# A change to a kernel

A Trainium2 kernel in raw Bass. Each change is traced through the code before it is run; then its result is given, and at the end why.

## The inputs

From the reference program:

~~~python
kernel_name = 'mk_adaln_d1_jaxref_r8_2fb08e'
~~~

The reference program's inputs, by name, type and shape:

~~~text
L0_attn_x: float32 [8, 1024, 128]
L0_attn_enc_q: float32 [8, 128, 16]
L0_attn_enc_v: float32 [8, 128, 16]
L0_attn_metric_w1: float32 [128, 64]
L0_attn_metric_b1: float32 [64]
L0_attn_metric_w2: float32 [64, 128]
L0_attn_metric_b2: float32 [128]
L0_attn_base_metric: float32 [8, 16]
L0_attn_hebb_U: float32 [8, 16, 4]
L0_attn_hebb_V: float32 [8, 4, 16]
L0_attn_decoder: float32 [128, 128]
L0_ffn_Wr: float32 [8, 128]
L0_ffn_A: float32 [8, 64, 128]
L0_ffn_Bw: float32 [8, 128, 64]
L0_c: float32 [8, 128]
L0_wmod: float32 [128, 768]
~~~

## The kernel

This version passes the check below. Parts that the changes do not touch are left out, as marked.

~~~python
from contextlib import ExitStack
import numpy as np
import concourse.bass as bass
from concourse import mybir
ALU = mybir.AluOpType
ACT = mybir.ActivationFunctionType
F32 = mybir.dt.float32
BF16 = mybir.dt.bfloat16
AX_X = mybir.AxisListType.X
P = 128
NB, T, D = 8, 1024, 128
NH, HD = 8, 16
WIN, TOPK = 64, 32
RANK = 4
NE, ER = 8, 64
NR, NG = 4, 2
TP = T + WIN
CH = P
NCH = NB * T // CH
CPB = T // CH
HALF = 512
VD = HD + 1
SW = 3 * WIN + 2 * HD
BIG = 1e30
GONE = -1e4
EPS_LN = 1e-5
GATE2 = 0.2 * 0.2
C_ID = 0
C_MASK = C_ID + P
C_UNF = C_MASK + SW
C_ROW = C_UNF + 2 * WIN
C_SELN = C_ROW + 3
C_SELQ = C_SELN + NG * NH
C_SELE = C_SELQ + NR * HD
C_BLK = C_SELE + HD
C_EXP = C_BLK + NG * NR
C_END = C_EXP + NE * ER
def constants():
    c = np.zeros((P, C_END), np.float32)
    c[:, C_ID:C_ID + P] = np.eye(P, dtype=np.float32)
    i = (np.arange(P) % WIN)[:, None]
    late = (np.arange(P) >= WIN)[:, None]
    j = np.arange(WIN)[None, :]
    own = np.where(j > i, BIG, np.where(j == i, -BIG, 0.0))
    before = np.where(j > i, 0.0, BIG)
    none = np.zeros_like(own)
    first, middle, last = np.where(late, none, before), np.where(late, before, own), np.where(late, own, none)
    c[:, C_MASK:C_MASK + 3 * WIN] = np.concatenate([first, middle, last], 1)
    c[:, C_UNF:C_UNF + 2 * WIN] = np.concatenate([np.where(late, middle, first), np.where(late, last, middle)], 1) <= 0
    e = np.arange(P) % 32
    r = np.arange(P) // 32
    c[:, C_ROW] = np.where(e < HD, -2.0, 0.0)
    c[:, C_ROW + 1] = e == HD + 1
    c[:, C_ROW + 2] = (e == HD) | (e == HD + 1)
    for p in range(P):
        if e[p] < HD:
            for g in range(NG):
                c[p, C_SELN + g * NH + NG * r[p] + g] = -0.5
            c[p, C_SELQ + r[p] * HD + e[p]] = 1.0
            c[p, C_SELE + e[p]] = 1.0
    for h in range(NH):
        c[h * RANK:(h + 1) * RANK, C_BLK + (h % NG) * NR + h // NG] = 1.0
    for x in range(NE):
        c[x, C_EXP + x * ER:C_EXP + (x + 1) * ER] = 1.0
    return c
def adaln_block(nc, x, encq, encv, w1, b1, w2, b2, base, hebu, hebv, dec, wr, amat, bmat, cin, wmod, consts, out):
    ctx = ExitStack()
    def sb(name, shape, dt=F32):
        return ctx.enter_context(nc.sbuf_tensor(name, shape, dt))
    def sem(name):
        return ctx.enter_context(nc.semaphore(name))
    with ctx:
        con = sb("con", [P, C_END])
        encq_sb = sb("encq_sb", [P, NG, P])
        encv_sb = sb("encv_sb", [P, P])
        w1_sb = sb("w1_sb", [P, NG, 64])
        b1_sb = sb("b1_sb", [64, 1])
        w2_sb = sb("w2_sb", [64, NG, P])
        b2_sb = sb("b2_sb", [P, NG])
        base_sb = sb("base_sb", [P, NG])
        hebu_sb = sb("hebu_sb", [NH * RANK, HD])
        hebv_sb = sb("hebv_sb", [NH * RANK, HD])
        dec_sb = sb("dec_sb", [P, D])
        wr_sb = sb("wr_sb", [P, NE])
        a_sb = sb("a_sb", [P, 4, D])
        b_sb = sb("b_sb", [P, 4, D])
        c_sb = sb("c_sb", [P, NB])
        wmod_sb = sb("wmod_sb", [P, 6 * D])
        x0_sb = sb("x0_sb", [NB, D])
        ident = con[:, C_ID:C_ID + P]
        seln = con[:, C_SELN:C_SELN + NG * NH].rearrange("p (g h) -> p g h", g=NG)
        unf = con[:, C_UNF:C_UNF + 2 * WIN].rearrange("p (v j) -> p v j", v=2)
        ident_bf = sb("ident_bf", [P, P], BF16)
        mask_bf = sb("mask_bf", [P, SW], BF16)
        bias = sb("bias", [P, 4])
        hT_all = sb("hT_all", [P, NB * TP])
        qT_all = sb("qT_all", [P, NG, NB * TP])
        dec_b = sb("dec_b", [P, NB, D])
        g_b = sb("g_b", [P, NB, D])
        selheb = sb("selheb", [P, NG, 2, NR * HD])
        aS = sb("aS", [P, NG, NB])
        modT = sb("modT", [P, 6, NB])
        ec = sb("ec", [P, NB])
        sil = sb("sil", [P, NB])
        modn = sb("modn", [NB, 6 * D])
        gn = sb("gn", [NB, 2, D])
        gsgn = sb("gsgn", [NB, 2, D])
        gabs = sb("gabs", [NB, 2, D])
        udiag = sb("udiag", [NH * RANK, NG, NR, 32])
        vdiag = sb("vdiag", [NH * RANK, NG, NR, HD])
        key = sb("key", [P, 2, NH * WIN])
        big = sb("big", [P, 2, 2, NH * CH])
        xp = big[:, 0].rearrange("p s (u c d) -> p (s u) c d", u=2, c=4)
        xn = key[:].rearrange("p h (c d) -> p h c d", c=4)
        st_p = sb("st_p", [P, 4, 4, 6])
        mv_p = sb("mv_p", [P, 4, 4, 2])
        rs_p = sb("rs_p", [P, 4, 4])
        qsum = sb("qsum", [P, NG, 2, NB])
        qsum8 = sb("qsum8", [P, NG, NB])
        sig = sb("sig", [P, NG, NB])
        h1 = sb("h1", [64, NB])
        sp = sb("sp", [P, 8, NG * NB])
        z8 = sb("z8", [NB, 9, P])
        s8 = sb("s8", [NB, 24, 8])
        o0T = sb("o0T", [P, NB])
        h0T = sb("h0T", [P, NB])
        gateT = sb("gateT", [NE, NB])
        mI = sb("mI", [P, 4, D])
        gate_er = sb("gate_er", [P, 4, NB])
        bsc = big[:].rearrange("p a s (b d) -> p (a s) b d", b=NB)
        hst = sb("hst", [P, 2, 3 * WIN])
        tst = sb("tst", [P, 2, NG, CH])
        sst = sb("sst", [P, 2, NG, SW])
        sqs = sb("sqs", [P, 2, NG, 3 * WIN])
        nst = sb("nst", [NH, 2, 3 * WIN])
        work = sb("work", [P, 2, NH * WIN])
        m8 = sb("m8", [P, NH, 8])
        wun = big[:, 0].rearrange("p s (h j) -> p s h j", h=NH)
        wts = big[:, 1].rearrange("p s (h t) -> p s h t", h=NH)
        vst = sb("vst", [P, 4, NH, 2, VD])
        qh = sb("qh", [P, 4, NH, 2 * HD])
        cst = sb("cst", [P, 2, NH, VD])
        den = sb("den", [P, 2, NH])
        rden = sb("rden", [P, 2, NH])
        selm = sb("selm", [P, 2, NG, NH])
        n2 = sb("n2", [P, 4, NH])
        n2g = sb("n2g", [P, 4, NH])
        lnn = sb("lnn", [P, NH])
        rnn = sb("rnn", [P, 2, NH])
        gat = sb("gat", [P, 4, NH])
        hsc = sb("hsc", [P, NH])
        t1 = sb("t1", [P, NH * HD])
        t2 = sb("t2", [P, NH * HD])
        osp = sb("osp", [P, 2, NH * HD])
        oT = sb("oT", [P, 2, CH])
        xs = sb("xs", [P, 4, D])
        x2 = sb("x2", [P, 2, D])
        st_c = sb("st_c", [P, 6])
        mv_c = sb("mv_c", [P, 2, 2])
        lv_c = sb("lv_c", [P, 1])
        nm_c = sb("nm_c", [P, 1])
        nb_c = sb("nb_c", [P, 1])
        rs_c = sb("rs_c", [P, 2])
        n_c = sb("n_c", [P, 2, D])
        h2T = sb("h2T", [P, 2, CH])
        yo = sb("yo", [P, 2, D])
        psD = ctx.enter_context(nc.psum_tensor("psD", [P, 4, 512], F32))
        psW = ctx.enter_context(nc.psum_tensor("psW", [P, 2, 512], F32))
        psC = ctx.enter_context(nc.psum_tensor("psC", [P, 512], F32))
        psX = ctx.enter_context(nc.psum_tensor("psX", [P, 512], F32))
        pH = psD[:].rearrange("p r (g x) -> p (r g) x", g=NG)
        pQH = pH[:, :, 3 * WIN:SW]
        pV = psW[:, 1, 0:2 * P].rearrange("p (v x) -> p v x", v=2)
        pC = psC[:, 0:NH * 2 * VD]
        pO = psX[:, 2 * P:3 * P]
        pAtt = psX[:, 3 * P:4 * P]
        pN2 = psX[:, 0:P]
        pY = psX[:, P:2 * P]
        pN = psW[0:NH, 0, 0:3 * WIN]
        pNN = psW[:, 0, 3 * WIN:3 * WIN + NH]
        con_in = sem("con_in")
        c_in = sem("c_in")
        wq_in = sem("wq_in")
        wts_in = sem("wts_in")
        bias_set = sem("bias_set")
        bf_set = sem("bf_set")
        ec_ready = sem("ec_ready")
        sil_ready = sem("sil_ready")
        pmod_ready = sem("pmod_ready")
        modT_ready = sem("modT_ready")
        modn_ready = sem("modn_ready")
        dve_chain = sem("dve_chain")
        pool_chain = sem("pool_chain")
        gates_n_ready = sem("gates_n_ready")
        pgate_ready = sem("pgate_ready")
        gaw_ready = sem("gaw_ready")
        decb_ready = sem("decb_ready")
        diag_ready = sem("diag_ready")
        pheb_ready = sem("pheb_ready")
        selheb_ready = sem("selheb_ready")
        xp_in = [sem(f"xp_in{i}") for i in range(4)]
        mv_ready = sem("mv_ready")
        lnv_p = sem("lnv_p")
        rs_ready = sem("rs_ready")
        st_ready = sem("st_ready")
        xn_ready = sem("xn_ready")
        pT_ready = sem("pT_ready")
        hT_ready = sem("hT_ready")
        pq_ready = sem("pq_ready")
        q_ready = sem("q_ready")
        qsum8_ready = sem("qsum8_ready")
        pads_ready = sem("pads_ready")
        sig_ready = sem("sig_ready")
        pm1_ready = sem("pm1_ready")
        h1_ready = sem("h1_ready")
        pm2_ready = sem("pm2_ready")
        z_ready = sem("z_ready")
        sp_act = sem("sp_act")
        sp_dve = sem("sp_dve")
        aS_ready = sem("aS_ready")
        p0_ready = sem("p0_ready")
        r0_act = sem("r0_act")
        r0_dve = sem("r0_dve")
        r0_pe = sem("r0_pe")
        gb_free = sem("gb_free")
        bsc_ready = sem("bsc_ready")
        pG_ready = sem("pG_ready")
        gatew_ready = sem("gatew_ready")
        gb_ready = sem("gb_ready")
        ones_set = sem("ones_set")
        waits_alone = sem("waits_alone")
        opnd_ready = sem("opnd_ready")
        s_ready = sem("s_ready")
        pn_ready = sem("pn_ready")
        nst_ready = sem("nst_ready")
        rows_in = [sem("rows_in0"), sem("rows_in1")]
        dist_ready = sem("dist_ready")
        v_ready = sem("v_ready")
        outer_ready = sem("outer_ready")
        d2_ready = sem("d2_ready")
        ln_done = sem("ln_done")
        key_ready = sem("key_ready")
        vst_ready = sem("vst_ready")
        qhs_ready = sem("qhs_ready")
        picked = sem("picked")
        square_done = sem("square_done")
        wsel_ready = sem("wsel_ready")
        w_ready = sem("w_ready")
        wt_ready = sem("wt_ready")
        wts_ready = sem("wts_ready")
        c_ready = sem("c_ready")
        cst_ready = sem("cst_ready")
        den_done = sem("den_done")
        rden_ready = sem("rden_ready")
        nm_done = sem("nm_done")
        nb_done = sem("nb_done")
        rs_done = sem("rs_done")
        n2_ready = sem("n2_ready")
        n2g_ready = sem("n2g_ready")
        lnn_done = sem("lnn_done")
        rnn_ready = sem("rnn_ready")
        mix_step = sem("mix_step")
        osp_ready = sem("osp_ready")
        po_ready = sem("po_ready")
        oT_ready = sem("oT_ready")
        att_ready = sem("att_ready")
        xs_in = [sem(f"xs_in{i}") for i in range(4)]
        x2_ready = sem("x2_ready")
        stc_ready = sem("stc_ready")
        mvc_ready = sem("mvc_ready")
        lnc_done = sem("lnc_done")
        nc_ready = sem("nc_ready")
        pn2_ready = sem("pn2_ready")
        h2T_ready = sem("h2T_ready")
        y_ready = sem("y_ready")
        yo_ready = sem("yo_ready")
        out_in = [sem("out_in0"), sem("out_in1")]
        def need(eng, s, value):
            if isinstance(value, int) and value <= 0:
                return
            eng.wait_ge(s, value)
        def wait_alone(eng, s, value):
            if isinstance(value, int) and value <= 0:
                return
            eng.wait_ge(s, value)
            if not isinstance(value, int):
                eng.sem_inc(waits_alone, 1)
        ROWS_IN = 16 * (1 + NR + NG + NG)
        FIRST, LAST = -3, NCH + 2
        LOOP0, LOOP1, UNROLL = 5, 58, 4
        def steps(eng, step, routing=None):
            for i in range(FIRST, LOOP0):
                if routing and i <= 1:
                    routing(i)
                step(i, i % UNROLL)
            with eng.Fori(LOOP0, LOOP1, UNROLL) as i0:
                for u in range(UNROLL):
                    step(i0 + u, (LOOP0 + u) % UNROLL)
            for i in range(LOOP1 + UNROLL - 1, LAST + 1):
                step(i, i % UNROLL)
        def there(i, off):
            return not isinstance(i, int) or 0 <= i + off < NCH
        def column(k):
            return k * CH + (k // CPB) * WIN
        block = ctx.enter_context(nc.Block())
        @block.sync
        def _(sync):
            xh = x.rearrange("(n c p) d -> p n c d", c=4, p=P)
            for n in range(2):
                sync.dma_start(xp[:, n], xh[:, n]).then_inc(xp_in[n], 16)
            sync.dma_start(c_sb[:], cin).then_inc(c_in, 16)
            sync.dma_start(wmod_sb[:], wmod).then_inc(c_in, 16)
            sync.dma_start(con[:], consts).then_inc(con_in, 16)
            sync.dma_start(encq_sb[:], encq).then_inc(wq_in, 16)
            for n in range(2, 4):
                sync.dma_start(xp[:, n], xh[:, n]).then_inc(xp_in[n], 16)
            for dst, src in ((encv_sb, encv), (w1_sb, w1), (b1_sb, b1), (w2_sb, w2), (b2_sb, b2), (base_sb, base),
                             (hebu_sb, hebu), (hebv_sb, hebv), (dec_sb, dec), (wr_sb, wr), (a_sb, amat), (b_sb, bmat)):
                sync.dma_start(dst[:], src).then_inc(wts_in, 16)
            sync.dma_start(x0_sb[:], x.rearrange("(b t) d -> b t d", b=NB)[:, 0, :]).then_inc(wts_in, 16)
            with sync.Fori(4, 2 * NB - 3, 4) as n0:
                for u in range(4):
                    sync.wait_ge(xn_ready, n0 - 3 + u)
                    sync.dma_start(xp[:, u], xh[:, bass.ds(n0 + u, 1)].squeeze(1)).then_inc(xp_in[u], 16)
            xc = x.rearrange("(n p) d -> p n d", p=P)
            oc = out.rearrange("(n p) d -> p n d", p=P)
            def step(i, ph):
                k = i - 3
                if there(i, -3):
                    s = (ph - 3) % 2
                    sync.wait_ge(yo_ready, k + 1)
                    sync.dma_start(oc[:, bass.ds(k, 1)].squeeze(1), yo[:, s]).then_inc(out_in[s], 16)
                k, s = i + 3, (ph + 3) % 2
                if there(i, 3):
                    c0 = column(k)
                    need(sync, dist_ready, k - 1)
                    sync.dma_start(hst[:, s], hT_all[:, bass.ds(c0, 3 * WIN)]).then_inc(rows_in[s], 16)
                    for r in range(NR):
                        rows = slice(32 * r, 32 * r + HD + 1)
                        sync.dma_start(tst[rows, s], qT_all[rows, :, bass.ds(c0 + WIN, CH)]).then_inc(rows_in[s], 16)
                    sync.wait_ge(nst_ready, k + 1)
                    for g in range(NG):
                        sync.dma_start(sst[HD:P:32, s, g, 0:3 * WIN], nst[g:NH:NG, s]).then_inc(rows_in[s], 16)
                    for g in range(NG):
                        sync.dma_start(tst[HD + 1:P:32, s, g], nst[g:NH:NG, s, WIN:3 * WIN]).then_inc(rows_in[s], 16)
                k = i + 1
                if there(i, 1):
                    need(sync, att_ready, k - 3)
                    sync.dma_start(xs[:, (ph + 1) % 4], xc[:, bass.ds(k, 1)].squeeze(1)).then_inc(xs_in[(ph + 1) % 4], 16)
# ... lines 350 to 357 left out
        def _(pool):
            links = [0]
            def link(ins):
                links[0] += 1
                ins.then_inc(pool_chain, 1)
                pool.wait_ge(pool_chain, links[0])
# ... lines 364 to 366 left out
            for s in range(4):
                nc.gpsimd.memset(vst[:, s, :, :, HD:VD], 1.0).then_inc(ones_set, 1)
            pool.wait_ge(con_in, 16)
            nc.gpsimd.tensor_copy(sst[:, :, :, 3 * WIN:3 * WIN + HD].rearrange("p s g e -> p (s g) e"),
                                  con[:, C_SELE:C_SELE + HD].unsqueeze(1).broadcast_to([P, 2 * NG, HD])).then_inc(ones_set, 1)
            nc.gpsimd.tensor_copy(ident_bf[:], ident).then_inc(bf_set, 1)
            nc.gpsimd.tensor_copy(mask_bf[:], con[:, C_MASK:C_MASK + SW]).then_inc(bf_set, 1)
            pool.wait_ge(wts_in, 16 * 13)
            pool.wait_ge(ones_set, 1)
            hk = NH * RANK
            for g in range(NG):
                blk = con[0:hk, C_BLK + g * NR:C_BLK + (g + 1) * NR].unsqueeze(2).broadcast_to([hk, NR, HD])
                for dst, src in ((udiag[:, g, :, 0:HD], hebu_sb), (vdiag[:, g], hebv_sb)):
                    nc.gpsimd.tensor_tensor(dst, src[:].unsqueeze(1).broadcast_to([hk, NR, HD]), blk,
                                            ALU.mult).then_inc(diag_ready, 1)
            with pool.Fori(0, NB) as b:
                c0 = b * TP
                pool.wait_ge(hT_ready, 2 * b + 1)
                nc.gpsimd.tensor_copy(hT_all[:, bass.ds(c0, WIN)],
                                      hT_all[:, bass.ds(c0 + WIN, 1)].broadcast_to([P, WIN])).then_inc(pads_ready, 1)
                pool.wait_ge(q_ready, 4 * b + 2)
                nc.gpsimd.tensor_copy(qT_all[:, :, bass.ds(c0, WIN)],
                                      qT_all[:, :, bass.ds(c0 + WIN, 1)].broadcast_to([P, NG, WIN])).then_inc(pads_ready, 1)
            pool.wait_ge(pads_ready, 2 * NB)
            pool.wait_ge(q_ready, 4 * NB)
            def step(i, ph):
                k, s, s4 = i - 2, ph % 2, (ph - 2) % 4
                if there(i, -2):
                    q, hb = qh[:, s4, :, 0:HD], qh[:, s4, :, HD:2 * HD]
                    h3 = "p (h e) -> p h e"
                    pool.wait_ge(rnn_ready, k + 1)
                    nc.gpsimd.tensor_tensor(hsc[:], gat[:, s4], rnn[:, s], ALU.mult).then_inc(mix_step, 1)
                    pool.wait_ge(cst_ready, 2 * (k + 1))
                    nc.gpsimd.tensor_tensor(t1[:].rearrange(h3, h=NH), cst[:, s, :, 0:HD], q, ALU.mult).then_inc(mix_step, 1)
                    pool.wait_ge(mix_step, 5 * k + 1)
                    nc.gpsimd.tensor_tensor(t2[:].rearrange(h3, h=NH), hb, hsc[:].unsqueeze(2).broadcast_to([P, NH, HD]),
                                            ALU.mult).then_inc(mix_step, 1)
                    pool.wait_ge(mix_step, 5 * k + 3)
                    nc.gpsimd.tensor_tensor(t2[:].rearrange(h3, h=NH), t2[:].rearrange(h3, h=NH), q, ALU.mult).then_inc(mix_step, 1)
                    pool.wait_ge(rden_ready, k + 1)
                    nc.gpsimd.tensor_tensor(t1[:].rearrange(h3, h=NH), t1[:].rearrange(h3, h=NH),
                                            rden[:, s].unsqueeze(2).broadcast_to([P, NH, HD]), ALU.mult).then_inc(mix_step, 1)
                    need(pool, po_ready, k - 1)
                    pool.wait_ge(mix_step, 5 * k + 5)
                    nc.gpsimd.tensor_tensor(osp[:, s], t1[:], t2[:], ALU.add).then_inc(osp_ready, 1)
                k, s, s4 = i - 1, (ph - 1) % 2, (ph - 1) % 4
                if there(i, -1):
                    need(pool, wt_ready, 8 * (k - 1))
                    for w in range(2):
                        pool.wait_ge(wsel_ready, 2 * k + 1 + w)
                        heads = slice(4 * w, 4 * w + 4)
                        nc.gpsimd.tensor_tensor(
                            wun[:, s, heads].rearrange("p h (v j) -> p h v j", v=2),
                            work[:, s].rearrange("p (h j) -> p h j", h=NH)[:, heads].unsqueeze(2).broadcast_to([P, 4, 2, WIN]),
                            unf.unsqueeze(1).broadcast_to([P, 4, 2, WIN]), ALU.mult).then_inc(w_ready, 1)
                k, s = i + 3, (ph + 3) % 2
                if there(i, 3):
                    b, c0 = k // CPB, column(k)
                    win = qT_all[:, :, bass.ds(c0, 3 * WIN)]
                    wait_alone(pool, pn_ready, k - 1)
                    nc.gpsimd.tensor_tensor(sqs[:, s], win, win, ALU.mult).then_inc(opnd_ready, 1)
                    if isinstance(i, int) and i == FIRST:
                        pool.wait_ge(aS_ready, 1)
                    wait_alone(pool, dist_ready, k - 1)
                    nc.gpsimd.tensor_tensor(sst[:, s, :, 0:3 * WIN], qT_all[:, :, bass.ds(c0, 3 * WIN)],
                                            aS[:, :, bass.ds(b, 1)].broadcast_to([P, NG, 3 * WIN]), ALU.mult).then_inc(s_ready, 1)
                    nc.gpsimd.tensor_tensor(selm[:, s], seln, aS[:, :, bass.ds(b, 1)].broadcast_to([P, NG, NH]),
                                            ALU.mult).then_inc(opnd_ready, 1)
                k, s4 = i + 1, (ph + 1) % 4
                if there(i, 1):
                    wait_alone(pool, n2_ready, k + 1)
                    wait_alone(pool, rnn_ready, k - 3)
                    nc.gpsimd.tensor_scalar(gat[:, s4], n2[:, s4], GATE2, 0.1, ALU.is_gt, ALU.mult).then_inc(n2g_ready, 1)
                    nc.gpsimd.tensor_scalar(n2g[:, s4], n2[:, s4], 1e-18, None, ALU.max).then_inc(n2g_ready, 1)
            def routing(i):
                if i == 0:
                    pool.wait_ge(r0_dve, 10)
                    for kt in range(2, 4):
                        nc.gpsimd.tensor_tensor(bsc[:, kt], b_sb[:, kt].unsqueeze(1).broadcast_to([P, NB, D]),
                                                gate_er[:, kt].unsqueeze(2).broadcast_to([P, NB, D]), ALU.mult).then_inc(bsc_ready, 1)
                if i == 1:
                    pool.wait_ge(pG_ready, 2)
            steps(pool, step, routing)
        @block.scalar
        def _(act):
# ... lines 452 to 455 left out
            def logvar(n, u):
                act.wait_ge(mv_ready, 4 * n + 4)
                nc.scalar.activation(rs_p[:, u], mv_p[:, u, :, 1], ACT.Ln, bias=bias[:, 0:1]).then_inc(lnv_p, 1)
            def invstd(n, u):
                act.wait_ge(lnv_p, n + 1)
                nc.scalar.activation(rs_p[:, u], rs_p[:, u], ACT.Exp, scale=-0.5).then_inc(rs_ready, 1)
# ... lines 462 to 464 left out
            act.wait_ge(pmod_ready, 1)
            nc.scalar.activation(modT[:].rearrange("p j b -> p (j b)"), psC[:, 0:6 * NB], ACT.Copy).then_inc(modT_ready, 1)
            act.wait_ge(pmod_ready, 2)
            for j in range(2):
# ... lines 469 to 471 left out
            def columns(n):
                return bass.ds((n // 2) * TP + WIN + (n % 2) * HALF, HALF)
            def to_hT(n, u):
                b = n // 2
                act.wait_ge(pT_ready, n + 1)
                nc.scalar.activation(hT_all[:, columns(n)], psW[:, u % 2], ACT.Identity, bias=modT[:, 0, bass.ds(b, 1)],
                                     scale=modT[:, 1, bass.ds(b, 1)]).then_inc(hT_ready, 1)
            def to_q(n, u):
                for g in range(NG):
                    act.wait_ge(pq_ready, 2 * n + g + 1)
                    nc.scalar.activation(qT_all[:, g, columns(n)], psD[:, 2 * (u % 2) + g], ACT.Relu,
                                         bias=con[:, C_ROW + 2:C_ROW + 3],
                                         accum_out=qsum[:, g, u % 2, bass.ds(n // 2, 1)]).then_inc(q_ready, 1)
            to_hT(0, 0)
            act.wait_ge(pheb_ready, 2)
            for g in range(NG):
                nc.scalar.activation(selheb[:, g, 1], psX[:, 256 + g * 64:320 + g * 64], ACT.Copy).then_inc(selheb_ready, 1)
            for s in range(2):
                nc.scalar.activation(sst[:, s, :, 3 * WIN + HD:SW], psX[:, 384:384 + NG * HD].rearrange("p (g e) -> p g e", g=NG),
                                     ACT.Copy).then_inc(selheb_ready, 1)
            logvar(2, 2)
# ... lines 493 to 507 left out
            act.wait_ge(pm1_ready, 1)
            nc.scalar.activation(h1[:], psX[0:64, 0:NB], ACT.Gelu, bias=b1_sb[:]).then_inc(h1_ready, 1)
            act.wait_ge(p0_ready, 1)
            nc.scalar.activation(z8[:, 0:2].rearrange("p a b -> p (a b)"), psW[0:NB, 1, 0:256], ACT.Copy).then_inc(r0_act, 1)
# ... lines 512 to 523 left out
            def routing(i):
                if i == -2:
                    act.wait_ge(r0_dve, 4)
                    nc.scalar.activation(s8[:, 7, 0:1], s8[:, 6, 1:2], ACT.Ln, bias=bias[0:NB, 0:1]).then_inc(r0_act, 1)
                    act.wait_ge(r0_act, 5)
                    nc.scalar.activation(s8[:, 7, 1:2], s8[:, 7, 0:1], ACT.Exp, scale=-0.5).then_inc(r0_act, 1)
                    act.wait_ge(r0_dve, 7)
                    nc.scalar.activation(s8[:, 11], s8[:, 8], ACT.Exp, bias=s8[:, 10, 0:1]).then_inc(r0_act, 1)
            def step(i, ph):
                def weights(w):
                    if there(i, -1):
                        wk = work[:, (ph - 1) % 2, w * 4 * WIN:(w + 1) * 4 * WIN]
                        act.wait_ge(picked, 16 * (i - 1) + 15 + w)
                        nc.scalar.activation(wk, wk, ACT.Square).then_inc(square_done, 1)
                        act.wait_ge(square_done, 2 * (i - 1) + 1 + w)
                        nc.scalar.activation(wk, wk, ACT.Exp, scale=-1.0).then_inc(wsel_ready, 1)
# ... lines 540 to 563 left out
                def to_wts(w):
                    if there(i, -1):
                        act.wait_ge(wt_ready, 8 * (i - 1) + 4 * w + 4)
                        need(act, c_ready, i - 2)
                        nc.scalar.activation(wts[:, (ph - 1) % 2, 4 * w:4 * w + 4].rearrange("p h t -> p (h t)"), psW[:, w],
                                             ACT.Copy).then_inc(wts_ready, 1)
# ... lines 570 to 596 left out
                if there(i, -3):
                    act.wait_ge(y_ready, k + 1)
                    need(act, out_in[s], 16 * (k // 2))
                    nc.scalar.activation(yo[:, s], pY, ACT.Copy).then_inc(yo_ready, 1)
                k, s, s4 = i - 1, (ph - 1) % 2, (ph - 1) % 4
                if there(i, -1):
# ... lines 603 to 628 left out
        def _(dve):
            links = [0]
            def link(ins):
                links[0] += 1
                ins.then_inc(dve_chain, 1)
                dve.wait_ge(dve_chain, links[0])
            v = nc.vector
            def stats(n, u):
                dve.wait_ge(xp_in[u], 16 * (n // 4) + 16)
                for c in range(4):
                    v.bn_stats(st_p[:, u, c], xp[:, u, c]).then_inc(st_ready, 1)
                for c in range(4):
                    wait_alone(dve, st_ready, 4 * n + c + 1)
                    v.bn_aggr(mv_p[:, u, c], st_p[:, u, c]).then_inc(mv_ready, 1)
            def normalise(n, u):
                dve.wait_ge(rs_ready, n + 1)
                need(dve, pT_ready, n - 1)
                for c in range(4):
                    last = v.tensor_scalar(xn[:, u % 2, c], xp[:, u, c], mv_p[:, u, c, 0:1],
                                           rs_p[:, u, c:c + 1], ALU.subtract, ALU.mult)
                last.then_inc(xn_ready, 1)
            def every_8th(b):
                dve.wait_ge(q_ready, 4 * b + 4)
                v.tensor_reduce(qsum8[:, :, bass.ds(b, 1)], qT_all[:, :, bass.ds(b * TP + WIN, T // 8, step=8)],
                                AX_X, ALU.add).then_inc(qsum8_ready, 1)
# ... lines 654 to 676 left out
            for g in range(NG):
                v.tensor_copy(selheb[:, g, 0], con[:, C_SELQ:C_SELQ + NR * HD]).then_inc(selheb_ready, 1)
            for n in range(2, 4):
                stats(n + 2, (n + 2) % 4)
# ... lines 681 to 699 left out
            def gate_weights(pr):
                dve.wait_ge(pgate_ready, pr + 1)
                two = slice(2 * pr, 2 * pr + 2)
                gate_ps = psC[:].rearrange("p (b u d) -> p b u d", b=2, u=2)
                v.tensor_tensor(dec_b[:, two], dec_sb[:].unsqueeze(1).broadcast_to([P, 2, D]), gate_ps[:, :, 0], ALU.mult)
                v.tensor_copy(g_b[:, two], gate_ps[:, :, 1]).then_inc(gatew_ready, 1)
            dve.wait_ge(wts_in, 16 * 13)
# ... lines 707 to 709 left out
            for g in range(NG):
                link(v.tensor_scalar(z[:, g], psX[:, 64 + g * NB:64 + (g + 1) * NB], b2_sb[:, g:g + 1], 0.1, ALU.add, ALU.mult))
            for g in range(NG):
                last = v.tensor_scalar(z[:, g], z[:, g], base_sb[:, g:g + 1], None, ALU.add)
# ... lines 714 to 733 left out
            link(v.scalar_tensor_tensor(out=sp[:, 7], in0=sp[:, 0], scalar=0.0, in1=sp[:, 6], op0=ALU.max, op1=ALU.add))
            v.tensor_scalar(aS[:].rearrange("p g b -> p (g b)"), sp[:, 7], con[:, C_ROW:C_ROW + 1],
                            con[:, C_ROW + 1:C_ROW + 2], ALU.mult, ALU.add).then_inc(aS_ready, 1)
            dve.wait_ge(r0_act, 4)
            link(v.tensor_tensor(s8[:, 5], s8[:, 4], s8[:, 3], ALU.mult))
            link(v.tensor_tensor(z8[:, 4].rearrange(h3, h=NH), hb0.rearrange(h3, h=NH),
                                 s8[:, 5].unsqueeze(2).broadcast_to([NB, NH, HD]), ALU.mult))
            total = TOPK * float(np.exp(-np.sqrt(1e-8)))
            link(v.scalar_tensor_tensor(out=z8[:, 5], in0=v0, scalar=total / (total + 1e-8), in1=z8[:, 4],
                                        op0=ALU.mult, op1=ALU.add))
            v.tensor_tensor(z8[:, 6], z8[:, 5], q0, ALU.mult).then_inc(r0_dve, 1)
            dve.wait_ge(r0_pe, 1)
            v.tensor_copy(o0T[:], psX[:, 128:128 + NB]).then_inc(r0_dve, 1)
            gate_weights(2)
            dve.wait_ge(r0_pe, 2)
            link(v.tensor_tensor(z8[:, 7], psX[0:NB, 256:384], gn[:, 0], ALU.mult))
            link(v.tensor_tensor(z8[:, 7], z8[:, 7], x0_sb[:], ALU.add))
            link(v.bn_stats(s8[:, 9, 0:6], z8[:, 7]))
# ... lines 752 to 755 left out
            dve.wait_ge(r0_pe, 3)
            link(v.tensor_tensor(h0T[:], psX[:, 136:136 + NB], modT[:, 4], ALU.mult))
            v.tensor_tensor(h0T[:], h0T[:], modT[:, 3], ALU.add).then_inc(r0_dve, 1)
            def routing(i):
                if i == -1:
                    dve.wait_ge(r0_pe, 4)
                    lg = s8[:, 8]
                    link(v.tensor_copy(lg, psX[0:NB, 144:144 + NE]))
                    link(v.max(s8[:, 9], lg))
                    v.tensor_scalar(s8[:, 10, 0:1], s8[:, 9, 0:1], -1.0, None, ALU.mult).then_inc(r0_dve, 1)
# ... lines 766 to 781 left out
                    dve.wait_ge(r0_pe, 5)
                    v.tensor_copy(gateT[:], psX[0:NE, 152:152 + NB]).then_inc(r0_dve, 1)
                    dve.wait_ge(r0_pe, 6)
                    v.tensor_copy(gate_er[:].rearrange("p k b -> p (k b)"), psX[:, 160:160 + 4 * NB]).then_inc(r0_dve, 1)
                if i == 0:
                    dve.wait_ge(r0_dve, 10)
                    for kt in range(2):
                        v.tensor_tensor(bsc[:, kt], b_sb[:, kt].unsqueeze(1).broadcast_to([P, NB, D]),
                                        gate_er[:, kt].unsqueeze(2).broadcast_to([P, NB, D]), ALU.mult).then_inc(bsc_ready, 1)
                if i == 1:
                    expert_matrices(0)
            def expert_matrices(half):
                four = slice(4 * half, 4 * half + 4)
                dve.wait_ge(pG_ready, half + 1)
                need(dve, gb_ready, half)
                link(v.tensor_tensor(mI[:], (psC, psX)[half][:].rearrange("p (b d) -> p b d", b=4),
                                     ident.unsqueeze(1).broadcast_to([P, 4, D]), ALU.add))
                v.tensor_tensor(g_b[:, four], g_b[:, four], mI[:], ALU.mult).then_inc(gb_ready, 1)
            def rounds(i, ph, rnd, between=None, late=None):
# ... lines 801 to 815 left out
                        last = v.match_replace(work[:, s, cols], m8[:, h], src[:, cols], GONE)
                    last.then_inc(picked, 1)
            def step(i, ph):
                if there(i, 0):
                    dve.wait_ge(key_ready, i + 1)
                    rounds(i, ph, 0, lambda: wait_alone(dve, w_ready, 2 * (i - 1)))
                    if isinstance(i, int) and i == 1:
                        expert_matrices(1)
                if there(i, 0):
                    rounds(i, ph, 1)
                k, s = i + 1, (ph + 1) % 2
                if there(i, 1):
                    dve.wait_ge(qhs_ready, k + 1)
                    e = key[:, s].rearrange("p (h j) -> p h j", h=NH)
                    v.scalar_tensor_tensor(out=e, in0=pH[:, :, WIN:2 * WIN], scalar=0.0, in1=e, op0=ALU.max, op1=ALU.min).then_inc(d2_ready, 1)
                if there(i, 0):
                    rounds(i, ph, 2)
                if there(i, -2):
                    dve.wait_ge(x2_ready, i - 1)
                    v.bn_stats(st_c[:], x2[:, ph % 2]).then_inc(stc_ready, 1)
                def between():
                    if there(i, -2):
                        wait_alone(dve, stc_ready, i - 1)
                        wait_alone(dve, nc_ready, i - 3)
                        v.bn_aggr(mv_c[:, ph % 2], st_c[:]).then_inc(mvc_ready, 1)
                    if there(i, -1):
                        s = (ph - 1) % 2
                        dve.wait_ge(cst_ready, 2 * i)
                        need(dve, rden_ready, i - 2)
                        v.tensor_scalar(den[:, s], cst[:, s, :, HD], 1e-8, None, ALU.add).then_inc(den_done, 1)
                def late():
                    if there(i, -1):
                        dve.wait_ge(den_done, i)
                        v.reciprocal(rden[:, (ph - 1) % 2], den[:, (ph - 1) % 2]).then_inc(rden_ready, 1)
                if there(i, 0):
                    rounds(i, ph, 3, between, late)
                else:
                    between()
                    late()
            steps(dve, step, routing)
        @block.tensor
        def _(pe):
            mm = nc.tensor.matmul
            pe.wait_ge(sil_ready, 1)
            for j in range(6):
                last = mm(psC[:, j * NB:(j + 1) * NB], wmod_sb[:, j * D:(j + 1) * D], sil[:], start=True, stop=True)
            last.then_inc(pmod_ready, 1)
            for j in range(2):
                last = mm(psW[0:NB, j, 0:384], sil[:], wmod_sb[:, j * 384:(j + 1) * 384], start=True, stop=True)
            last.then_inc(pmod_ready, 1)
            pe.wait_ge(con_in, 16)
            pe.wait_ge(wq_in, 16)
            pe.wait_ge(modn_ready, 2)
            def to_pT(n, u):
                pe.wait_ge(xn_ready, n + 1)
                need(pe, hT_ready, n - 1)
                for c in range(4):
                    last = nc.tensor.transpose(psW[:, u % 2, c * P:(c + 1) * P], xn[:, u % 2, c], ident)
                last.then_inc(pT_ready, 1)
            def to_pq(n, u):
                pe.wait_ge(hT_ready, n + 1)
                for g in range(NG):
                    mm(psD[:, 2 * (u % 2) + g], encq_sb[:, g],
                       hT_all[:, bass.ds((n // 2) * TP + WIN + (n % 2) * HALF, HALF)],
                       start=True, stop=True).then_inc(pq_ready, 1)
            to_pT(0, 0)
            to_pT(1, 1)
            pe.wait_ge(diag_ready, 2 * NG)
            for g in range(NG):
                mm(psX[:, 384 + g * HD:384 + (g + 1) * HD], udiag[:, g].rearrange("k r e -> k (r e)"), hebv_sb[:],
                   start=True, stop=True)
                mm(psX[:, 256 + g * 64:320 + g * 64], udiag[:, g].rearrange("k r e -> k (r e)"),
                   vdiag[:, g].rearrange("k r e -> k (r e)"), start=True, stop=True).then_inc(pheb_ready, 1)
            to_pq(0, 0)
            with pe.Fori(1, 2 * NB - 6, 4) as n0:
                for u in range(4):
                    to_pT(n0 + u + 1, u)
                    to_pq(n0 + u, u + 1)
            for n in range(2 * NB - 3, 2 * NB):
                if n + 1 < 2 * NB:
                    to_pT(n + 1, n + 1)
                to_pq(n, n)
            def gate_rows(pr):
                pe.wait_ge(gates_n_ready, 1)
                need(pe, gatew_ready, pr)
                for j in range(2):
                    last = mm(psC[:, j * 256:(j + 1) * 256], con[0:NB, 2 * pr + j:2 * pr + j + 1].broadcast_to([NB, P]),
                              gn[:].rearrange("b u d -> b (u d)"), start=True, stop=True)
                last.then_inc(pgate_ready, 1)
            gate_rows(0)
            pe.wait_ge(wts_in, 16 * 13)
            pe.wait_ge(sig_ready, 1)
            pe.wait_ge(selheb_ready, 2 * NG + 2)
            for g in range(NG):
                last = mm(psX[0:64, 0:NB], w1_sb[:, g], sig[:, g], start=(g == 0), stop=(g == NG - 1))
            last.then_inc(pm1_ready, 1)
            pe.wait_ge(q_ready, 4 * NB)
            first = slice(WIN, NB * TP, TP)
            for g in range(NG):
                o = psW[0:NB, 1, 0:256].rearrange("p (a r g e) -> p a r g e", a=2, r=NR, g=NG)[:, :, :, g]
                mm(o, qT_all[:, g, first], selheb[:, g].rearrange("p a (r e) -> p a r e", r=NR), start=True, stop=True)
            mm(psW[0:NB, 1, 256:384], hT_all[:, first], encv_sb[:], start=True, stop=True).then_inc(p0_ready, 1)
            pe.wait_ge(h1_ready, 1)
            for g in range(NG):
                last = mm(psX[:, 64 + g * NB:64 + (g + 1) * NB], w2_sb[:, g], h1[:], start=True, stop=True)
            last.then_inc(pm2_ready, 1)
            gate_rows(1)
            gate_rows(2)
            pe.wait_ge(bf_set, 2)
            pe.wait_ge(ones_set, 6)
            def routing(i):
                if i == -2:
                    pe.wait_ge(z_ready, 1)
                    pe.wait_ge(r0_dve, 2)
                    nc.tensor.transpose(psX[:, 128:128 + NB], z8[:, 6], con[0:NB, 0:NB]).then_inc(r0_pe, 1)
                    pe.wait_ge(r0_dve, 3)
                    mm(psX[0:NB, 256:384], o0T[:], dec_sb[:], start=True, stop=True).then_inc(r0_pe, 1)
                    gate_rows(3)
                    pe.wait_ge(r0_dve, 5)
                    nc.tensor.transpose(psX[:, 136:136 + NB], z8[:, 8], con[0:NB, 0:NB]).then_inc(r0_pe, 1)
                    pe.wait_ge(r0_dve, 6)
                    mm(psX[0:NB, 144:144 + NE], h0T[:], wr_sb[:], start=True, stop=True).then_inc(r0_pe, 1)
                if i == -1:
                    pe.wait_ge(r0_dve, 8)
                    nc.tensor.transpose(psX[0:NE, 152:152 + NB], s8[:, 20], con[0:NB, 0:NB]).then_inc(r0_pe, 1)
                    pe.wait_ge(r0_dve, 9)
                    for kt in range(4):
                        last = mm(psX[:, 160 + kt * NB:160 + (kt + 1) * NB], con[0:NE, C_EXP + kt * P:C_EXP + (kt + 1) * P],
                                  gateT[:], start=True, stop=True)
                    last.then_inc(r0_pe, 1)
                if i == 0:
                    pe.wait_ge(bsc_ready, 4)
                    pe.wait_ge(gatew_ready, NB // 2)
                    for half, bank in enumerate((psC, psX)):
                        for kt in range(4):
                            last = mm(bank[:], a_sb[:, kt], bsc[:, kt, 4 * half:4 * half + 4].rearrange("p b d -> p (b d)"),
                                      start=(kt == 0), stop=(kt == 3))
                        last.then_inc(pG_ready, 1)
            def bank_of(r):
                return psD[:, r].rearrange("p (g x) -> p g x", g=NG)
            def masks(r):
                mm(bank_of(r)[:, :, 0:SW], ident_bf[:], mask_bf[:].unsqueeze(1).broadcast_to([P, NG, SW]), start=True,
                   stop=False, skip_group_check=True)
            def distances(s):
                for g in range(NG):
                    for r in range(NR):
                        strip = slice(32 * r, 32 * r + HD + 2)
                        last = mm(bank_of(r)[:, g, 0:SW], tst[strip, s, g], sst[strip, s, g], start=False,
                                  stop=(g == NG - 1), skip_group_check=True)
                return last
            def step(i, ph):
                def weights_T(w):
                    k, s = i - 1, (ph - 1) % 2
                    if there(i, -1):
                        pe.wait_ge(w_ready, 2 * k + 1 + w)
                        if w == 0:
                            need(pe, nst_ready, min(k + 4, NCH) if isinstance(k, int) else k + 4)
                        need(pe, wts_ready, 2 * k - 1 + w)
                        if w == 1:
                            need(pe, vst_ready, min(k + 3, NCH) if isinstance(k, int) else k + 3)
                        for h in range(4 * w, 4 * w + 4):
                            nc.tensor.transpose(psW[:, w, (h % 4) * P:(h % 4 + 1) * P], wun[:, s, h],
                                                ident).then_inc(wt_ready, 1)
                weights_T(0)
                s, x4 = ph % 2, (ph - 2) % 4
                if there(i, -2):
                    k = i - 2
                    pe.wait_ge(xs_in[x4], 16 * (k // 4) + 16)
                    pe.wait_ge(oT_ready, k + 1)
                    mm(pAtt, ident, xs[:, x4], start=True, stop=False)
                    mm(pAtt, oT[:, s], dec_b[:, bass.ds(k // CPB, 1)].squeeze(1), start=False, stop=True).then_inc(att_ready, 1)
                weights_T(1)
                k, s = i - 3, (ph - 3) % 2
                if there(i, -3):
                    pe.wait_ge(nc_ready, k + 1)
                    need(pe, x2_ready, min(k + 2, NCH) if isinstance(k, int) else k + 2)
                    nc.tensor.transpose(pN2, n_c[:, s], ident).then_inc(pn2_ready, 1)
                k, s, s4 = i - 1, (ph - 1) % 2, (ph - 1) % 4
                if there(i, -1):
                    if isinstance(i, int) and i == 1:
                        pe.wait_ge(gb_ready, 2)
                    need(pe, cst_ready, 2 * k)
                    pe.wait_ge(vst_ready, k + 1)
                    for h in range(NH):
                        if h % 4 == 0:
                            pe.wait_ge(wts_ready, 2 * k + 1 + h // 4)
                        last = mm(pC[:, h * 2 * VD:(h + 1) * 2 * VD], wts[:, s, h],
                                  vst[:, s4, h].rearrange("p v e -> p (v e)"), start=True, stop=True)
                    last.then_inc(c_ready, 1)
                k, s = i - 3, (ph - 3) % 2
                if there(i, -3):
                    pe.wait_ge(h2T_ready, k + 1)
                    mm(pY, ident, x2[:, s], start=True, stop=False)
                    mm(pY, h2T[:, s], g_b[:, bass.ds(k // CPB, 1)].squeeze(1), start=False, stop=True).then_inc(y_ready, 1)
                k, s = i + 3, (ph + 3) % 2
                if there(i, 3):
                    pe.wait_ge(opnd_ready, 2 * (k + 1))
                    need(pe, nst_ready, k)
                    need(pe, wts_ready, 2 * (k - 3))
                    for g in range(NG):
                        mm(pN, selm[:, s, g], sqs[:, s, g], start=(g == 0), stop=(g == NG - 1))
                    for g in range(NG):
                        last = mm(pNN, sqs[:, s, g, WIN:3 * WIN], seln[:, g], start=(g == 0), stop=(g == NG - 1))
                    last.then_inc(pn_ready, 1)
                k, s = i + 2, (ph + 2) % 2
                if there(i, 2):
                    pe.wait_ge(rows_in[s], ROWS_IN * (k // 2) + ROWS_IN)
                    need(pe, vst_ready, k)
                    need(pe, wts_ready, 2 * (k - 2))
                    for v in range(2):
                        last = mm(pV[:, v], hst[:, s, v * WIN:(v + 2) * WIN], encv_sb[:], start=True, stop=True)
                    last.then_inc(v_ready, 1)
                    need(pe, d2_ready, k)
                    for r in range(NR):
                        masks(r)
                    distances(s).then_inc(dist_ready, 1)
                if there(i, -1):
                    pe.wait_ge(osp_ready, i)
                    need(pe, yo_ready, i - 2)
                    nc.tensor.transpose(pO, osp[:, (ph - 1) % 2], ident).then_inc(po_ready, 1)
            steps(pe, step, routing)
def kernel(**inputs):
    import concourse.bacc as bacc
    from concourse.bass_utils import run_bass_kernel_spmd
    a = {k.replace("L0_", ""): np.asarray(v) for k, v in inputs.items()}
    def padded(w):
        w = w.reshape(w.shape[:-1] + (NR, NG, HD))
        w = np.moveaxis(w, -2, -3)
        w = np.pad(w, [(0, 0)] * (w.ndim - 1) + [(0, 32 - HD)])
        return w.reshape(w.shape[:-3] + (NG, P))
    encq = a["attn_enc_q"].transpose(1, 0, 2).reshape(D, P)
    arrays = {
        "x": a["attn_x"].reshape(NB * T, D),
        "encq": padded(encq),
        "encv": a["attn_enc_v"].transpose(0, 2, 1).reshape(P, D).T,
        "w1": padded(a["attn_metric_w1"].T).transpose(2, 1, 0),
        "b1": a["attn_metric_b1"].reshape(64, 1),
        "w2": padded(a["attn_metric_w2"]),
        "b2": padded(a["attn_metric_b2"]).T,
        "base": padded(a["attn_base_metric"].reshape(P)).T,
        "hebu": a["attn_hebb_U"].transpose(0, 2, 1).reshape(NH * RANK, HD),
        "hebv": a["attn_hebb_V"].reshape(NH * RANK, HD),
        "dec": a["attn_decoder"],
        "wr": a["ffn_Wr"].T,
        "amat": a["ffn_A"].reshape(4, P, D).transpose(1, 0, 2),
        "bmat": a["ffn_Bw"].transpose(0, 2, 1).reshape(4, P, D).transpose(1, 0, 2),
        "cin": a["c"].T,
        "wmod": a["wmod"],
        "consts": constants(),
    }
    nc = bacc.Bacc("TRN2", target_bir_lowering=False, num_devices=1)
    arrays = {f"in_{k}": np.ascontiguousarray(v) for k, v in arrays.items()}
    args = [nc.dram_tensor(k, v.shape, F32, kind="ExternalInput").ap() for k, v in arrays.items()]
    args.append(nc.dram_tensor("out_0", (NB * T, D), F32, kind="ExternalOutput").ap())
    adaln_block(nc, *args)
    r = run_bass_kernel_spmd(nc, [arrays], core_ids=[0])
    return r.results[0]["out_0"].reshape(NB, T, D)
~~~

## The check

Each version is built for the chip and then run in the instruction-level simulator with its race detector on. The run must end, and the outputs must be finite and agree with the reference within bounds. A version can fail by a data race, a semaphore race, a deadlock, NaN or inf, wrong values, a read of memory that it has not written, or a refusal by the build. The simulator fills memory that was never written with NaN and refuses most reads of bytes that still belong to an earlier tile.

## Change 1, to the kernel above

~~~diff
--- before.py
+++ after.py
@@ -173,6 +173,7 @@
         pV = psW[:, 1, 0:2 * P].rearrange("p (v x) -> p v x", v=2)
         pC = psC[:, 0:NH * 2 * VD]
         pO = psX[:, 2 * P:3 * P]
+        pIdle = psC[0:1, NH * 2 * VD:512]
         pAtt = psX[:, 3 * P:4 * P]
         pN2 = psX[:, 0:P]
         pY = psX[:, P:2 * P]
@@ -963,6 +964,8 @@
                         last = mm(bank_of(r)[:, g, 0:SW], tst[strip, s, g], sst[strip, s, g], start=False,
                                   stop=(g == NG - 1), skip_group_check=True)
                 return last
+            def keep_clock():
+                mm(pIdle, con[:, 0:1], con[:, 0:512 - NH * 2 * VD], start=True, stop=True)
             def step(i, ph):
                 def weights_T(w):
                     k, s = i - 1, (ph - 1) % 2
@@ -1002,6 +1005,7 @@
                         last = mm(pC[:, h * 2 * VD:(h + 1) * 2 * VD], wts[:, s, h],
                                   vst[:, s4, h].rearrange("p v e -> p (v e)"), start=True, stop=True)
                     last.then_inc(c_ready, 1)
+                    keep_clock()
                 k, s = i - 3, (ph - 3) % 2
                 if there(i, -3):
                     pe.wait_ge(h2T_ready, k + 1)
@@ -1030,9 +1034,11 @@
                         masks(r)
                     distances(s).then_inc(dist_ready, 1)
                 if there(i, -1):
+                    keep_clock()
                     pe.wait_ge(osp_ready, i)
                     need(pe, yo_ready, i - 2)
                     nc.tensor.transpose(pO, osp[:, (ph - 1) % 2], ident).then_inc(po_ready, 1)
+                    keep_clock()
             steps(pe, step, routing)
 def kernel(**inputs):
     import concourse.bacc as bacc
~~~

### Trace

1. Hunks in order.
- Hunk 1: new view `pIdle = psC[0:1, 272:512]` (NH*2*VD = 8*2*17 = 272): partition 0, 240 fp32 columns of the single bank `psC`, beside `pC = psC[:, 0:272]`.
- Hunk 2: `keep_clock()`, one matmul into `pIdle` from `con`, `start=True, stop=True`, no wait, no increment.
- Hunk 3: one call directly after `last.then_inc(c_ready, 1)`.
- Hunk 4: two calls under `there(i, -1)`, one after `distances(s).then_inc(dist_ready, 1)` and before `pe.wait_ge(osp_ready, i)`, one after the `pO` transpose.

2. Operands. The stationary `con[:, 0:1]` is [128, 1], the moving `con[:, 0:240]` is [128, 240], the output is [1, 240] fp32, 960 bytes at byte 1088, ending at 2048, inside one bank and starting at partition 0. Both inputs are fp32 in SBUF, filled by the DMA that `pe.wait_ge(con_in, 16)` covers, and no printed line rewrites `con`. The matmul reads only written bytes and is legal on TensorE.

3. Written-bits. The Trainium skill, "PSUM — Partial Sum Buffer", states that a first matmul clears the bits of its whole bank on the quadrants it writes, and leaves the data. Does that break an open group in `psC`? The eight `pC` matmuls are each `start=True, stop=True`. The only printed multi-matmul group there is the `routing(0)` group, `start=(kt == 0), stop=(kt == 3)`, issued before step 0, while the first `keep_clock()` comes in step 1. The values in `pC` stay intact.

4. Semaphores. No increment or wait is added or removed, so `c_ready`, `dist_ready` and `po_ready` count as before: one per chunk, 64 in all. The new matmuls wait on nothing and cannot close a cycle.

5. Are prologue contents of `psC[0, 272:512]` still being read at the first call? `gate_weights` reads precede `pe.wait_ge(gatew_ready, NB // 2)` in `routing(0)`. `expert_matrices(0)` reads all of `psC` and then increments `gb_ready`; step 1 has `pe.wait_ge(gb_ready, 2)` ahead of the `pC` matmuls and so ahead of hunk 3's call. That wait closes the overlap.

6. Who reads `pC` in the steady state? The line that fills `cst` and increments `cst_ready` is in the left-out part of `step` and is not guessed at. The printed lines fix the protocol: PE increments `c_ready` on the last `pC` matmul; `need(pe, cst_ready, 2 * k)` holds PE back before it overwrites `pC`; `pool.wait_ge(cst_ready, 2 * (k + 1))` precedes the read of `cst[:, s, :, 0:HD]`, shape [P, NH, HD]. PE cannot read PSUM, nor can GpSimd or DMA, so ScalarE or VectorE evacuates `pC`, on all 128 partitions including quadrant 0, between `c_ready` = k+1 and `cst_ready` = 2(k+1).

7. Hunk 3's call, by hand. Step i = 1, k = 0: `c_ready` reaches 1, the evacuation may begin, and the next PE instruction writes `psC` partition 0. PE's waits so far include `cst_ready` >= 0 only (skipped); `cst_ready` >= 2 is awaited in step 2. The reader is released by `c_ready`, which fires on the matmul before `keep_clock()`, so nothing places the new write before the read, and nothing places it after. Middle trip i = 30, k = 29: PE has seen `cst_ready` 58, the read in flight ends at 60. Last trip i = 64, k = 63: seen 126, read ends at 128. The same window is open on all 64 chunks.

8. Do the disjoint columns help? The read covers 0:272 and the write 272:512. The same PSUM page states that two engines on one bank and quadrant collide even at different addresses, a TensorE write against a ScalarE or VectorE read included, and that guarding must go by bank and quadrant. Partition 0 lies in quadrant 0 of the bank being read: this is an unordered bank conflict.

9. Hunk 4's calls. In step i, `osp_ready` >= i follows Pool's wait `cst_ready` >= 2(k+1) with k = i-1, that is 2i, which is the full evacuation of this step's `pC`. The call after the `pO` transpose is therefore ordered behind the read, and the next read waits on a later `c_ready`; matmuls complete in program order per the Trainium skill, "TensorE: Matmul & The Clock Gate". The call before `pe.wait_ge(osp_ready, i)` has no printed wait on `cst_ready` = 2i ahead of it: a second exposed write, later than that of step 7.

10. Weighing. Build, values, written-bits and semaphore counts show no fault. The missing order in step 7 exists on every schedule and is met first at i = 1; the first call of hunk 4 ranks behind it. The version is expected to stop on a PSUM bank conflict in `psC` between `keep_clock()` and the evacuation of `pC`. The extra matmuls leave the intended result unchanged, so this is a real optimisation attempt.

Verdict before the run: it fails with a data race (chance of passing: 14 in 100).

### Result

The version failed with a data race.

~~~text
PsumBankConflict: PSUM bank conflict (core 0): Activation READ(psC) and the earlier PE WRITE(psC) both use PSUM bank 6, partitions 0-31, and nothing orders them: the earlier instruction is PE instruction #215 and engine Activation is only synchronized with PE instructions through #214.
Prior Instruction I-4523 :  PE Matmult out=[dt.float32@psC_set+272:[[512, 1], [1, 240]]] in=[dt.float32@con_set:[[1099, 128], [1, 240]], dt.float32@con_set:[[1099, 128], [1, 1]]] start_tensor_calc=True stop_tensor_calc=True tile_size=(128, 32) tile_position=(0, 0) 
Current Instruction I-1466 : ACT Activation wait:S[c_ready]>=1 out=[dt.float32@cst_set:[[272, 64], [1, 136]]] in=[dt.float32@psC_set:[[512, 64], [34, 8], [1, 17]], 0, 1, 0] func=ActivationFunctionType.Copy  update:S[cst_ready]++1
~~~

## Trying a fix

Step 7 found it: PE #215 is hunk 3's `keep_clock()`, while `c_ready`>=1 releases Activation at #214, in bank 6, partitions 0-31. A repair must put that write before `c_ready` and, for step 9's call, wait for `cst_ready` = 2i.

~~~diff
--- before.py
+++ after.py
@@ -966,5 +966,5 @@
                 return last
             def keep_clock():
-                mm(pIdle, con[:, 0:1], con[:, 0:512 - NH * 2 * VD], start=True, stop=True)
+                return mm(pIdle, con[:, 0:1], con[:, 0:512 - NH * 2 * VD], start=True, stop=True)
             def step(i, ph):
                 def weights_T(w):
@@ -1005,6 +1005,5 @@
                         last = mm(pC[:, h * 2 * VD:(h + 1) * 2 * VD], wts[:, s, h],
                                   vst[:, s4, h].rearrange("p v e -> p (v e)"), start=True, stop=True)
-                    last.then_inc(c_ready, 1)
-                    keep_clock()
+                    keep_clock().then_inc(c_ready, 1)
                 k, s = i - 3, (ph - 3) % 2
                 if there(i, -3):
@@ -1035,4 +1034,5 @@
                     distances(s).then_inc(dist_ready, 1)
                 if there(i, -1):
+                    pe.wait_ge(cst_ready, 2 * i)
                     keep_clock()
                     pe.wait_ge(osp_ready, i)
~~~

With `c_ready` on the idle matmul, the evacuation follows all nine writes, since matmuls complete in order; the count stays one per chunk. The call after `distances` now follows both `cst_ready` increments, and the last call follows the same wait. The new wait adds no cycle: `osp_ready` >= i, awaited next, already depends on `cst_ready` >= 2i through Pool. The remaining risk is a left-out reader of `psC` or a limit on waits in the loop, both unlikely. Chance of passing: 93 in 100.

The patched version passed the check.

The run confirms both patched places together, in the simulator and not on a chip. The patch cures the fault and keeps all three filler calls. It gives up an overlap: the call before `osp_ready` now waits for both `cst_ready` increments of its chunk, and the copy starts one matmul later. No run moved the `c_ready` increment without also adding the new wait, so the need for that wait is not proven. The try's "must" is too strict for hunk 3's call as well: placing that call behind a wait for `cst_ready` >= 2(k+1) would also order its write, after the read instead of before it.

## Why change 1 failed

The deciding rule stands in the Trainium skill, "PSUM — Partial Sum Buffer": accesses by two engines must be kept apart per bank and quadrant, not per address. That page reports such collisions raising a hardware error on trn2, with the reader mostly getting wrong data. Before the change, `c_ready` sat on the last PE write to `psC` before the copy, and `need(pe, cst_ready, 2 * k)` held back the next one.

The trace in hindsight. Steps 7 and 8 decided it, and both hold. Step 6 could not quote the left-out line that fills `cst` and inferred a ScalarE or VectorE reader; the message settles it as a ScalarE copy. Two `cst_ready` increments per chunk fit a first copy over 64 partitions. Step 9's exposed write before `pe.wait_ge(osp_ready, i)` was not tested by the failing run, which stopped at the first conflict, and the printed code does not show whether left-out ScalarE lines order it indirectly. The patched version puts an explicit wait there, so its pass does not answer that question.

To carry over. For a filler matmul aimed at unused PSUM columns, list the other engines that access the same bank and quadrant, and check that a semaphore places the matmul before or after each access. A matmul issued after the instruction that carries the increment releasing the reader is not covered by that increment.
